# A change to a kernel

A Trainium2 kernel in Tile. Each change is traced through the code before it is run; then its result is given, and at the end why.

## The reference

~~~python
import numpy as np
import jax
import jax.numpy as jnp
def _softmax(x, axis=-1):
    return jax.nn.softmax(x, axis=axis)
def _gelu(x):
    return jax.nn.gelu(x, approximate=True)
def _silu(x):
    return jax.nn.silu(x)
def _sigmoid(x):
    return jax.nn.sigmoid(x)
def _layernorm(x, axis=-1, eps=1e-5):
    m = jnp.mean(x, axis=axis, keepdims=True)
    v = jnp.var(x, axis=axis, keepdims=True)
    return (x - m) / jnp.sqrt(v + eps)
def _scatter_add(tgt, idx, src, axis=0):
    return tgt.at[idx].add(src)
def _segment_sum(src, seg, n):
    return jax.ops.segment_sum(src, seg, n)
kernel_name = 'mk_adj_preln_d1_adj_256_c98efe'
def setup_inputs(seed: int = 0):
    np.random.seed(seed)
    _w = jnp.asarray
    def _rec_inputs():
        import jax
        import jax.numpy as jnp
        _gk = jax.random.key(seed)
        x = 7.22e-05 + 1 * jax.random.normal(jax.random.fold_in(_gk, 1), (32, 512, 256), jnp.float32)
        _w = (1.0 + jnp.arange(512, dtype=jnp.float32)) ** -0.5
        _w = _w / _w.mean()
        _pij = jnp.clip(0.0625 * _w[:, None] * _w[None, :], 0.0, 1.0)
        _a = jax.random.uniform(jax.random.fold_in(_gk, 2), (32, 512, 512)) < _pij
        _a = jnp.logical_or(_a, jnp.swapaxes(_a, -1, -2))
        _a = jnp.logical_or(_a, jnp.eye(512, dtype=bool))
        _af = _a.astype(jnp.float32)
        adj = _af
        return x, adj
    x, adj = _rec_inputs()
    def _L0_gnn_setup():
        import jax, jax.numpy as jnp
        import numpy as np
        from jax import lax
        DIM = 256
        EPS = 1e-05
        def _bn(h, g, b, m, v):
            scale = g / jnp.sqrt(v + EPS)
            return h * scale[None, :, None] + (b - m * scale)[None, :, None]
        def _conv1d(h, w, pad):
            return lax.conv_general_dilated(h, w, window_strides=(1,), padding=[(pad, pad)], dimension_numbers=('NCH', 'OIH', 'NCH'))
        key = jax.random.key(seed)
        ks = jax.random.split(key, 16)
        bs, n, d = (16, 2048, DIM)
        s = 0.05
        return {'x': jax.random.normal(ks[0], (bs, n, d), jnp.float32), 'mask': jnp.ones((bs, n, n), jnp.float32), 'w_se': jax.random.normal(ks[1], (3, d), jnp.float32) * s, 'b_se': jnp.zeros((3,), jnp.float32), 'conv1_w': jax.random.normal(ks[2], (d, d, 1), jnp.float32) * s, 'bn1_g': jnp.ones((d,), jnp.float32), 'bn1_b': jnp.zeros((d,), jnp.float32), 'bn1_m': jnp.zeros((d,), jnp.float32), 'bn1_v': jnp.ones((d,), jnp.float32), 'conv2_w': jax.random.normal(ks[3], (d, d, 17), jnp.float32) * s, 'bn2_g': jnp.ones((d,), jnp.float32), 'bn2_b': jnp.zeros((d,), jnp.float32), 'bn2_m': jnp.zeros((d,), jnp.float32), 'bn2_v': jnp.ones((d,), jnp.float32), 'w_msg': jax.random.normal(ks[4], (d, d), jnp.float32) * s, 'b_msg': jnp.zeros((d,), jnp.float32), 'w_ih': jax.random.normal(ks[5], (3 * d, 2 * d), jnp.float32) * s, 'b_ih': jnp.zeros((3 * d,), jnp.float32), 'w_hh': jax.random.normal(ks[6], (3 * d, d), jnp.float32) * s, 'b_hh': jnp.zeros((3 * d,), jnp.float32)}
    _L0_gnn_all = _L0_gnn_setup()
    _L0_gnn_in = {k: v for k, v in _L0_gnn_all.items() if k in ('w_se', 'b_se', 'conv1_w', 'bn1_g', 'bn1_b', 'bn1_m', 'bn1_v', 'conv2_w', 'bn2_g', 'bn2_b', 'bn2_m', 'bn2_v', 'w_msg', 'b_msg', 'w_ih', 'b_ih', 'w_hh', 'b_hh', )}
    del _L0_gnn_all
    return {
        "x": x,
        "adj": adj,
        "L0_gnn_w_se": _L0_gnn_in["w_se"],
        "L0_gnn_b_se": _L0_gnn_in["b_se"],
        "L0_gnn_conv1_w": _L0_gnn_in["conv1_w"],
        "L0_gnn_bn1_g": _L0_gnn_in["bn1_g"],
        "L0_gnn_bn1_b": _L0_gnn_in["bn1_b"],
        "L0_gnn_bn1_m": _L0_gnn_in["bn1_m"],
        "L0_gnn_bn1_v": _L0_gnn_in["bn1_v"],
        "L0_gnn_conv2_w": _L0_gnn_in["conv2_w"],
        "L0_gnn_bn2_g": _L0_gnn_in["bn2_g"],
        "L0_gnn_bn2_b": _L0_gnn_in["bn2_b"],
        "L0_gnn_bn2_m": _L0_gnn_in["bn2_m"],
        "L0_gnn_bn2_v": _L0_gnn_in["bn2_v"],
        "L0_gnn_w_msg": _L0_gnn_in["w_msg"],
        "L0_gnn_b_msg": _L0_gnn_in["b_msg"],
        "L0_gnn_w_ih": _L0_gnn_in["w_ih"],
        "L0_gnn_b_ih": _L0_gnn_in["b_ih"],
        "L0_gnn_w_hh": _L0_gnn_in["w_hh"],
        "L0_gnn_b_hh": _L0_gnn_in["b_hh"],
    }
def reference(x, adj, L0_gnn_w_se, L0_gnn_b_se, L0_gnn_conv1_w, L0_gnn_bn1_g, L0_gnn_bn1_b, L0_gnn_bn1_m, L0_gnn_bn1_v, L0_gnn_conv2_w, L0_gnn_bn2_g, L0_gnn_bn2_b, L0_gnn_bn2_m, L0_gnn_bn2_v, L0_gnn_w_msg, L0_gnn_b_msg, L0_gnn_w_ih, L0_gnn_b_ih, L0_gnn_w_hh, L0_gnn_b_hh):
    import jax
    import jax.numpy as jnp
    def _L0_gnn_ref(x, mask, w_se, b_se, conv1_w, bn1_g, bn1_b, bn1_m, bn1_v, conv2_w, bn2_g, bn2_b, bn2_m, bn2_v, w_msg, b_msg, w_ih, b_ih, w_hh, b_hh):
        import jax, jax.numpy as jnp
        import numpy as np
        from jax import lax
        DIM = 256
        EPS = 1e-05
        def _bn(h, g, b, m, v):
            scale = g / jnp.sqrt(v + EPS)
            return h * scale[None, :, None] + (b - m * scale)[None, :, None]
        def _conv1d(h, w, pad):
            return lax.conv_general_dilated(h, w, window_strides=(1,), padding=[(pad, pad)], dimension_numbers=('NCH', 'OIH', 'NCH'))
        d = x.shape[-1]
        xc = jnp.transpose(x, (0, 2, 1))
        h = _bn(_conv1d(xc, conv1_w, 0), bn1_g, bn1_b, bn1_m, bn1_v)
        h = jax.nn.relu(h)
        h = _bn(_conv1d(h, conv2_w, 8), bn2_g, bn2_b, bn2_m, bn2_v)
        x_conv = jnp.transpose(jax.nn.relu(h + xc), (0, 2, 1))
        s = x @ w_se.T + b_se
        sq = jnp.sum(s * s, axis=-1)
        dist = sq[:, :, None] + sq[:, None, :] - 2.0 * jnp.einsum('bnd,bmd->bnm', s, s)
        A = jnp.exp(-dist) * mask
        msg = jax.nn.relu(x @ w_msg.T + b_msg)
        x_nmp = jnp.einsum('bnm,bmd->bnd', A, msg)
        x_in = jnp.concatenate([x_conv, x_nmp], axis=-1)
        gi = x_in @ w_ih.T + b_ih
        gh = x @ w_hh.T + b_hh
        gi_r, gi_z, gi_n = (gi[..., :d], gi[..., d:2 * d], gi[..., 2 * d:])
        gh_r, gh_z, gh_n = (gh[..., :d], gh[..., d:2 * d], gh[..., 2 * d:])
        r = jax.nn.sigmoid(gi_r + gh_r)
        z = jax.nn.sigmoid(gi_z + gh_z)
        nn_ = jnp.tanh(gi_n + r * gh_n)
        return (1.0 - z) * nn_ + z * x
    h = jnp.maximum(_layernorm(x, axis=-1), 0.0)
    x = x + _L0_gnn_ref(h, adj, L0_gnn_w_se, L0_gnn_b_se, L0_gnn_conv1_w, L0_gnn_bn1_g, L0_gnn_bn1_b, L0_gnn_bn1_m, L0_gnn_bn1_v, L0_gnn_conv2_w, L0_gnn_bn2_g, L0_gnn_bn2_b, L0_gnn_bn2_m, L0_gnn_bn2_v, L0_gnn_w_msg, L0_gnn_b_msg, L0_gnn_w_ih, L0_gnn_b_ih, L0_gnn_w_hh, L0_gnn_b_hh)
    return x
~~~

## The kernel

This version passes the check below. Parts that the changes do not touch are left out, as marked.

~~~python
from contextlib import ExitStack
import concourse.bass as bass
import concourse.tile as tile
from concourse import mybir
from concourse.masks import make_identity
from concourse._compat import with_exitstack
F32 = mybir.dt.float32
BF16 = mybir.dt.bfloat16
AF = mybir.ActivationFunctionType
ALU = mybir.AluOpType
PSUM = bass.MemoryType.PSUM
P = 128
# ... lines 13 to 16 left out
    ("bn1_g", 2), ("bn2_g", 2), ("bn1_b", 2), ("bn2_b", 2),
    ("bn1_m", 2), ("bn2_m", 2), ("bn1_v", 2), ("bn2_v", 2),
    ("b_ih", 6), ("b_hh", 6),
]
_COL = {}
_NCOL = 0
for _n, _w in _VECS:
    _COL[_n] = _NCOL
    _NCOL += _w
from itertools import islice
# ... lines 27 to 33 stand in the diff
TURNED = 8
LEAD = 9
LONE = 6
HALF = 256
ORDER = (3, 0, 4, 2, 1)
GSCALE = (0.5, -0.5, -1.0 / 6.0, 1.0 / 6.0, 1.0)
@with_exitstack
def kernel_body(
    ctx: ExitStack,
    tc: tile.TileContext,
    x: bass.AP,
    adj: bass.AP,
    vecs: bass.AP,
    b_se: bass.AP,
    b_msg: bass.AP,
    w_se: bass.AP,
    w_msg: bass.AP,
    conv1_w: bass.AP,
    conv2_w: bass.AP,
    w_ih: bass.AP,
    w_hh: bass.AP,
    out: bass.AP,
):
    nc = tc.nc
    B, N, D = x.shape
    NT = N // P
    ND = D // P
    NH, NZ, RV = ND * UG, 2 * ND * UG, ND * (UG + 1)
    def sizes(g):
        nu = STARTS[g + 1] - STARTS[g]
        return nu, ND * nu, 2 * ND * nu, ND * (nu + 1)
    now = 0.0
    LAG = 0.17
    BUSY = 0.5
    HAND = 0.04
    MADE, BORN = {}, {}
    def region(a):
        step = a.ap[0][0]
        size = 1 + sum((c - 1) * s for s, c in a.ap[1:])
        if a.tensor.name in ON_PSUM:
            return 0, P, 0, N
# ... lines 75 to 81 stand in the diff
                yield k, end
    def released(name):
        return max([BORN.get(name, 0.0), *MADE.get(name, {}).values()])
    def done(*tiles):
        at = 0.0
        for a in tiles:
            for k, end in met(a.tensor.name, region(a)):
                if k[4]:
                    at = max(at, end + HAND)
        return at
    def after(who, outs, ins):
# ... lines 93 to 97 left out
        for a in outs:
            at = max(at, BORN.get(a.tensor.name, 0.0))
# ... lines 100 to 112 left out
    class Pool:
        def __init__(self, pool, bufs, on_dram=False, on_psum=False):
# ... lines 115 to 117 left out
        def tile(self, shape, dtype, **more):
            t = self.pool.tile(shape, dtype, **more)
            self.made.append(t.tensor.name)
            BORN[t.tensor.name] = self.born
            if self.on_psum:
                ON_PSUM.add(t.tensor.name)
            if self.on_dram:
                ON_DRAM.add(t.tensor.name)
            elif "name" in more:
                ring = self.rings.setdefault(more["name"], [])
                n = more.get("bufs", self.bufs)
                if len(ring) >= n:
                    BORN[t.tensor.name] = released(ring[-n]) + HAND
                ring.append(t.tensor.name)
            return t
        def over(self):
            return max(map(released, self.made)) + HAND
        def free(self, name, bufs=None):
            ring, n = self.rings.get(name, []), bufs or self.bufs
            return released(ring[-n]) + HAND if len(ring) >= n else 0.0
    ON_DRAM, ON_PSUM = set(), set()
    def pool_of(where, name, bufs, **more):
        pool = where.enter_context(tc.tile_pool(name=name, bufs=bufs, **more))
        return Pool(pool, bufs, more.get("space") == bass.MemoryType.DRAM, more.get("space") == PSUM)
    const = pool_of(ctx, "const", 1)
    front = pool_of(ctx, "front", 2)
    cv = pool_of(ctx, "cv", 1)
    dram = pool_of(ctx, "dram", 1, space=bass.MemoryType.DRAM)
# ... lines 146 to 151 left out
    def elements(t):
        n = 1
        for k in t.shape[1:]:
# ... lines 155 to 157 left out
    class Engine:
# ... lines 159 to 161 left out
        def dma_start(self, dst, src, **more):
            run = 4 * min(dst.ap[-1][1], src.ap[-1][1])
            name = "P" if self.name == "POOL" else "H"
            lanes = LANES.setdefault(name, [0.0] * 8)
            at = max(self.free, after("DMA", [dst], [src]), lanes[0])
# ... lines 167 to 172 left out
            flow = (self.free + (2.6 if name == "P" else 1.85), 4 * elements(dst) * dst.shape[0] / rate)
            FLOW.append(flow)
# ... lines 175 to 208 left out
        now = max(now, after("PE", [out], ins)) + took
        more = 0.15 if took < 0.1 and elements(out) > P else 0.0
        note("PE", [out], ins, now + 0.163 + more)
    def matmul(ps, lhsT, rhs, **more):
        nonlocal narrow
        few = lhsT.shape[0] < 32
        on_pe(ps, [lhsT, rhs], (0.065 if few else max(0.2235, 0.005 + elements(ps) / 600.0)) + 0.1 * (few != narrow))
        narrow = few
        nc.tensor.matmul(ps, lhsT, rhs, **more)
# ... lines 218 to 226 left out
        nc.tensor.matmul(ps, a, identb, start=True, stop=True)
# ... lines 228 to 252 left out
    def settle_stores():
        while STORES:
            STORES.pop(0)()
    XS, HT, HB, HR, HR_AT, HG, XN, XR = {}, {}, {}, {}, {}, {}, {}, {}
# ... lines 257 to 262 left out
    begun = told = 0
# ... lines 264 to 273 left out
    def load(b, xs=None):
# ... lines 275 to 277 left out
        NORM_AT[b] = done(XS[b])
    def row_free():
        return len(HTS) < 2 or not (HTS[-2] in HR or HTS[-2] is None and turning)
# ... lines 281 to 283 left out
    def load_row(b):
        if b not in HR and row_free():
            HTS.append(b)
            settle_stores()
            HR[b] = front.tile([P, ND, N], F32, name="hT", bufs=2)
            sp.dma_start(HR[b], HD[b])
            HR_AT[b] = done(HR[b])
    def load_graph(b):
        if b < B and b not in HG and begun > b:
            settle_stores()
            HG[b] = front.tile([P, ND, N], F32, name="hTg", bufs=1)
            sp.dma_start(HG[b], HD[b])
    def load_gates(b):
        if b >= B or b in HB:
            return
        settle_stores()
        HB[b] = late.tile([P, ND, N], F32, name="hTb", bufs=2)
        sp.dma_start(HB[b], HD[b])
        HB_AT[b] = done(HB[b])
    def load_conv(b):
        if b < B and b not in XC and evacuated.get(b, 1e9) <= now:
            XC[b] = late.tile([P, ND, N], F32, name="xconv", bufs=2)
            sp.dma_start(XC[b], CD[b])
            XC_AT[b] = done(XC[b])
    def residual(b):
        if b not in XC or b in RES or now < max(XC_AT.get(b, 1e9), HB_AT.get(b, 1e9)):
            return
        dve.tensor_tensor(XC[b], XC[b], HB[b], op=ALU.add)
# ... lines 312 to 316 left out
    def load_sums(b):
        if b < B and b not in XN:
            settle_stores()
# ... lines 320 to 322 left out
            XN_AT[b] = done(XN[b])
    prep_ctx = ExitStack()
    prep = pool_of(prep_ctx, "prep", 1)
# ... lines 326 to 329 left out
    w1 = const.tile([P, ND, D], F32, name="w1")
    sp.dma_start(w1, conv1_w)
    wraw = prep.tile([P, ND, 2, 3, 3, D], F32, name="wraw")
    pool.memset(wraw[:, :, 0, 0, 0, :], 0.0)
    wflat = wraw.rearrange("p i a b c o -> p i (a b c) o")
    wmsg = const.tile([P, ND, D + 3], F32, name="wmsg")
    bmsg = const.tile([P, D + 3], F32, name="bmsg")
# ... lines 337 to 342 left out
    def rsqrt(dst, var):
        n = dst.shape[-1]
        t = front.tile([P, 4], F32, name="veps")
        dve.tensor_scalar(t[:, :n], var, EPS, None, op0=ALU.add)
# ... lines 347 to 351 left out
    def bn_affine(rs):
# ... lines 353 to 355 left out
        dve.tensor_tensor(sc, g, rs, op=ALU.mult)
        t = const.tile([P, 2 * ND], F32, name="bn_t")
        dve.tensor_tensor(t, m, sc, op=ALU.mult)
        dve.tensor_tensor(sh, bb, t, op=ALU.subtract)
# ... lines 360 to 362 left out
        return h1[:, : Q * sizes(g)[3]].rearrange("p (q i v) -> p q i v", q=Q, i=ND)
    def zeros(g):
        at = input_of(g)
        for b in range(B + 1):
            v = U * b - STARTS[g]
            if 0 <= v <= sizes(g)[0]:
                pool.memset(at[:, : Q if v == sizes(g)[0] else LEAD, :, v : v + 1], 0.0)
                if v > 0:
                    pool.memset(at[:, Q - 1 : Q, :, v - 1 : v], 0.0)
    zeros(0)
# ... lines 373 to 385 stand in the diff
                m = self.masks[b, c] = front.tile([P, N], F32, name="m_sb", bufs=4)
                rows = adj[b].rearrange("(k i) m -> i k m", i=32)
                if b < TURNED:
                    sp.dma_start(m, adj[b, c * P : (c + 1) * P, :])
                for g in range(P // 32 if b >= TURNED else 0):
                    at = c * P + 32 * g
                    sp.dma_start(
                        m[32 * g : 32 * g + 32, :].rearrange("i (k j) -> i k j", j=32),
                        rows[:, :, at : at + 32],
# ... lines 395 to 397 left out
    def norm(b):
        xs = XS[b]
        st = front.tile([P, NT, 6], F32, name="st")
        mv = front.tile([P, NT, 2], F32, name="mv")
        rstd = front.tile([P, NT], F32, name="rstd")
        shift = front.tile([P, NT], F32, name="shift")
        step = NT // 2 if b == 0 else NT
        for c in range(NT):
# ... lines 406 to 409 left out
            if c % 2:
                yield done(rstd) + 0.3 if c == NT - 1 and b != 1 else 0.0
        for c0 in range(0, NT, step):
            k = slice(c0, c0 + step)
            dve.scalar_tensor_tensor(
                shift[:, k], mv[:, k, 0], -1.0, rstd[:, k], op0=ALU.mult, op1=ALU.mult
            )
            if b != 1:
                scaled.add(b)
            yield dve.free + 0.2 if b != 1 else 0.0
            for c in range(c0, c0 + step):
                if b == 0 and c % 2:
                    dve.tensor_scalar(
                        xs[:, c, :], xs[:, c, :], rstd[:, c : c + 1], shift[:, c : c + 1],
                        op0=ALU.mult, op1=ALU.add,
# ... lines 425 to 427 left out
                act.activation(
                    xs[:, c, :], xs[:, c, :], AF.Identity if b < TURNED else AF.Relu,
                    bias=shift[:, c : c + 1], scale=rstd[:, c : c + 1],
                )
                if c % 2 and c < NT - 1:
                    yield act.free + LAG if b != 1 else 0.0
    def norm_some(b):
        if now < NORM_AT[b] or b in scaled and act.free > now + BUSY:
            return False
        NORM_AT[b] = next(NORMS[b], NORM_AT[b])
        if NORMS[b].gi_frame is None:
# ... lines 439 to 441 left out
    def norm_t(b, d):
        xn = XS[b]
        if d == 0:
            settle_stores()
            HT[b] = front.tile([P, ND, N], F32, name="hT", bufs=2)
        ps = bank()
        for c in range(NT):
            turn(ps[:, c * P : (c + 1) * P], xn[:, c, d * P : (d + 1) * P])
        act.activation(HT[b][:, d, :], ps, AF.Relu)
        if d == ND - 1:
            XS.pop(b)
            if b < DIRECT:
                HG[b] = HT[b]
            store_at(act.free + 0.4, HD[b], HT[b])
    def conv1(g, b, o):
        hT = HT[b] if g == 0 else HR[b]
        v0, at = U * b - STARTS[g], input_of(g)
# ... lines 459 to 461 left out
        ps = bank()
# ... lines 463 to 467 left out
        parts = [
            (slice(LEAD, Q), first, full - first, Q * first),
            (slice(0, LEAD), max(first, 1), min(last + 1, U) - max(first, 1), Q * max(first, 1) - LEAD),
        ]
        for q, v, k, n in parts:
            src = bass.AP(ps.tensor, ps.offset + n - n0, [ps.ap[0], (1, LEAD), (Q, k)])
            act.activation(
                at[:, q, o, v0 + v : v0 + v + k], src, AF.Relu,
                bias=bn1_sh[:, o : o + 1], scale=bn1_sc[:, o : o + 1],
            )
        if last == U:
            act.activation(
                at[:, LEAD : LEAD + N - Q * full, o, v0 + full], ps[:, Q * full - n0 : n1 - n0],
                AF.Relu, bias=bn1_sh[:, o : o + 1], scale=bn1_sc[:, o : o + 1],
            )
    def fives(src, n, rv, new, again=None):
        flat = src.rearrange("p q e -> p (q e)")
        def get(k, some=n):
            return src[:, k : k + 3 * some - 2 : 3, :]
        def sub(dst, a, b):
            if n == 2 and a > 2:
                dve.tensor_tensor(dst, over(a), get(b) if b < 3 else over(b), op=ALU.subtract)
                return
            some = n if a < 3 else n - 1
            dve.tensor_tensor(dst[:, :some, :], get(a, some), get(b, some), op=ALU.subtract)
            if a > 2:
                at = [src[:, 3 * n - 3 + b, :], flat[:, (b - 3) * rv + 1 : (b - 2) * rv + 1]]
                dve.tensor_tensor(
                    dst[:, some, :], flat[:, (a - 3) * rv + 1 : (a - 2) * rv + 1], at[b > 2],
                    op=ALU.subtract,
                )
        def over(k):
            e = src[:, k, :]
            return bass.AP(e.tensor, e.offset, [e.ap[0], (1 - 3 * rv, 2), (1, rv)])
        def less2(dst, a, b):
            dve.scalar_tensor_tensor(dst, a, -2.0, b, op0=ALU.mult, op1=ALU.add)
        d1 = new()
        sub(d1, 3, 1)
        yield d1
        t = new()
        sub(t, 2, 0)
        yield None
        less2(t, t, d1)
        yield t
        if not again:
            t = new()
        sub(t, 4, 2)
        yield None
        less2(t, d1, t)
        yield t
        f2 = new()
        sub(f2, 3, 2)
        yield None
        t = new()
# ... lines 522 to 525 left out
        less2(f2, get(1), f2)
        yield f2
    def fives_alone(src, n, rv, t):
        flat = src.rearrange("p q e -> p (q e)")
        def each(op, ks):
            for m, some in ((slice(0, n - 1), None), (n - 1, flat)):
                def part(k):
                    if k is None:
                        return t[:, m, :]
                    if some is None or k < 3:
                        return src[:, k : k + 3 * n - 5 : 3, :] if some is None else src[:, 3 * n - 3 + k, :]
                    return flat[:, (k - 3) * rv + 1 : (k - 2) * rv + 1]
                op(t[:, m, :], *[part(k) for k in ks])
        def whole(op, ks):
            op(t, *[t if k is None else src[:, k : k + 3 * n - 2 : 3, :] for k in ks])
        def minus(a, b):
            op = lambda dst, x, y: dve.tensor_tensor(dst, x, y, op=ALU.subtract)
            (each if max(k for k in (a, b) if k is not None) > 2 else whole)(op, (a, b))
        def times(by):
            op = lambda dst, x, y: dve.scalar_tensor_tensor(dst, x, by, y, op0=ALU.mult, op1=ALU.add)
            def run(a, b):
                (each if max(k for k in (a, b) if k is not None) > 2 else whole)(op, (a, b))
# ... lines 548 to 554 left out
        ):
            for k, (op, a, b) in enumerate(steps):
                op(a, b)
                yield t if k == len(steps) - 1 else None
    def phases(name, n, rv, bufs):
        t = cv.tile([P, n * RV], F32, name=name, bufs=bufs)
        return t[:, : n * rv].rearrange("p (q e) -> p q e", e=rv)
    def x1_of(where, rv):
        t = where.tile([P, 6 * RV], F32, name="x1", bufs=1)
        return t[:, : 6 * rv].rearrange("p (q e) -> p q e", e=rv)
    def operands(g):
        rv = sizes(g)[3]
        h = h1[:, : Q * rv].rearrange("p (q e) -> p q e", q=Q)
        if g == 0:
            more = iter([cv, prep] * 2)
            firsts = fives(h, 6, rv, lambda: x1_of(next(more), rv), again=True)
        else:
            firsts = fives_alone(h, 6, rv, x1_of(cv, rv))
        for x1 in firsts:
            yield None
            if x1 is not None:
                yield from fives(x1, 2, rv, lambda: phases("x2", 2, rv, 6))
    def ends(x2, rv):
        xd = phases("xd", 2, rv, 2)
        d0 = x2[:, 0, :]
        d02 = bass.AP(d0.tensor, d0.offset, [d0.ap[0], (1, 2), (1, rv)])
        dve.tensor_tensor(
            xd, d02, x2[:, 1:2, :].to_broadcast([P, 2, rv]), op=ALU.subtract
# ... lines 583 to 602 stand in the diff
    FIRST_FAST = 0
    W_BASE, taken = [], 0
    def new_w():
        nonlocal taken
        taken += 1
        return cv.tile([P, ND, D], F32, name="w", bufs=RING)
    def store_w(dst, src):
        later(act.free + 0.3, lambda: pool.dma_start(dst, src))
    def store_sum(dst, a, b):
        def first():
            end = pool.dma_start(dst, a)
            later(end + 4.0, lambda: pool.dma_start(dst, b, accum_op=ALU.add))
# ... lines 615 to 658 stand in the diff
                WS.append(w)
                W_AT.append(act.free + LAG)
                yield 0.0
    def weights_again():
        for m in range(25, 25 * NG):
            W_BASE.append(taken)
            w = {}
            for k in (1,) if m % 25 == LONE else (2, 0, 1):
                yield
                w[k] = new_w()
                sp.dma_start(w[k], WD[m % 25][:, k])
            WS.append(w)
            W_AT.append(done(*(w.values() if isinstance(w, dict) else [w])))
    again = weights_again()
    def load_weights(done):
        while len(WS) >= 25 and taken < done + RING and next(again, 0) is None:
# ... lines 675 to 679 left out
    def sum_all(to=1e9):
        nonlocal summed_to
        while SUMS and summed_to < to:
            summed_to += 1
            SUMS.pop(0)[1]()
    def summed(g):
        nonlocal read
        y = None
        _, nh, nz, _ = sizes(g)
        def columns(name, **more):
            return cv.tile([P, NZ], F32, name=name, **more)[:, :nz]
        def add(dst, a, b, op=ALU.add):
            SUMS.append((sums_at, lambda: dve.tensor_tensor(dst, a, b, op=op)))
        def onto(f, z, op=ALU.add):
            SUMS.append((
                sums_at, lambda: dve.tensor_tensor(y[:, :, f], y[:, :, f], z, op=op)
            ))
        def more(dst, a, k, b, op=ALU.add):
            SUMS.append((
                sums_at, lambda: dve.scalar_tensor_tensor(dst, a, k, b, op0=ALU.mult, op1=op)
            ))
        def both(dst, ps):
            nonlocal bank_at, sums_at
            if len(ps) == 1:
                act.activation(dst, ps[0], AF.Copy)
            else:
                for k, half in enumerate(ps):
                    n = half.shape[-1]
                    act.activation(dst[:, k * n : (k + 1) * n], half, AF.Copy)
# ... lines 709 to 711 left out
        for j1 in ORDER:
# ... lines 713 to 722 left out
            add(z[:, 0, :], z[:, 0, :], n3)
# ... lines 724 to 732 left out
            add(n2, n1, n2, ALU.subtract)
            more(n1, n1, 2.0, n2, ALU.subtract)
            add(zends, zends, n1[:, None, :].to_broadcast([P, 2, nz]))
            more(z[:, 1, :], n3, 2.0, n2)
            read = summed_to + len(SUMS)
            if j1 == 3:
                def first(z=z):
                    nonlocal y
                    y = cv.tile([P, 9 * NZ], F32, name="y")[:, : 9 * nz].rearrange("p (e f n) -> p e f n", e=3, f=3)
                    for f in range(3):
                        later(dve.free + 0.1, lambda f=f: act.activation(
                            y[:, :, f], z, AF.Copy, scale=float(1 << f)
                        ))
                SUMS.append((None, first))
            elif j1 in (0, 4):
                onto(j1 // 2, z)
            else:
                for f in range(3):
                    onto(f, z, ALU.subtract if (f, j1) == (1, 2) else ALU.add)
        SUMS.append((sums_at, lambda: EVAC.extend(
            (dve.free + 0.3, y, g, b, o) for b in batches(g) for o in range(ND)
# ... lines 754 to 756 left out
    def batches(g):
        return range(STARTS[g] // U, (STARTS[g + 1] - 1) // U + 1)
    def evacuate():
# ... lines 760 to 763 left out
        nu, nh, _, _ = sizes(g)
        v0 = U * b - STARTS[g]
        first, last = max(0, -v0), min(U, nu - v0)
        c = o * nu + v0 + first
        ys = y.rearrange("p e f (h n) -> p (e f) h n", h=2)
        if g == 0 and b < 2:
# ... lines 770 to 772 left out
            for dst, src in (
                (XC[b][:, o, : Q * full].rearrange("p (u h k) -> p k h u", h=2, k=9), ys[:, :, :, c : c + full]),
                (XC[b][:, o, Q * full :], ys[:, : N - Q * full, 0, c + full]),
            ):
                act.activation(
                    dst, src, AF.Identity, bias=bn2_sh[:, o : o + 1], scale=bn2_sc[:, o : o + 1]
# ... lines 779 to 783 left out
        act.activation(
            part.rearrange("p (u h k) -> p k h u", h=2, k=9),
            ys[:, :, :, c : c + last - first],
            AF.Identity, bias=bn2_sh[:, o : o + 1], scale=bn2_sc[:, o : o + 1],
        )
        PARTS.append(1e9)
# ... lines 790 to 805 left out
    def all_operands():
        for g in range(NG):
            yield from operands(g)
    xs = all_operands()
    def operand_some():
# ... lines 811 to 815 left out
        got = next(xs)
        if got is not None:
            X2.append(got)
            X_AT.append(dve.free + LAG)
# ... lines 820 to 823 left out
    def prepare_some():
# ... lines 825 to 827 left out
        prepare_at = next(prepare)
        return True
    def convolution():
        nonlocal at_product, cps, wide, in_product, pair
        def product(ps, *terms, clear=(True, True)):
            for o in range(ND):
                pairs = [
                    (w[k][:, i, o * P : (o + 1) * P], t[:, at + i * (nu + 1) : at + i * (nu + 1) + nu])
                    for k, t, at in terms
                    for i in range(ND)
                ]
                for n, (lhsT, rhs) in enumerate(pairs):
                    matmul(
                        ps[:, o * nu : (o + 1) * nu], lhsT, rhs,
                        start=(n == 0 and clear[o]), stop=(n == len(pairs) - 1),
                        skip_group_check=True,
                    )
        done = None
        def hand():
            nonlocal done, in_product
            in_product = False
            if done is not None:
                got, done = done, None
                sums.send(got)
        for g in range(NG):
            sums = summed(g)
            next(sums)
            nu, nh, nz, rv = sizes(g)
            if g == 1:
                first_ctx.close()
                cps = pool_of(ctx, "cps2", 1, space=PSUM)
                pair = [cps.tile([P, N], F32, name=f"ps_c{k}") for k in range(2)]
                matmul(pair[1][:, :NH], ident, h1[:, :NH], start=True, stop=True)
                wide = True
            for n in range(25):
                at_product = m = 25 * g + n
# ... lines 864 to 869 stand in the diff
                    late_pools()
                yield lambda: len(X2) > m and len(WS) > m
                for k in (m, m + 1):
                    if 25 <= k < len(X2) and k not in XD and k % 25 != LONE:
                        XD[k] = ends(X2[k], sizes(k // 25)[3])
                        X_AT[k] = dve.free + LAG
                yield max(X_AT[m], W_AT[m], bank_at if g > 0 else 0.0)
                if exp_waits:
                    yield lambda: not exp_waits
                    yield bank_at
# ... lines 880 to 890 stand in the diff
                    if n == LONE:
                        for k in range(2):
                            product(ps[k], (1, x2[:, 1 - k, :], k), clear=(True, False))
                    else:
                        product(ps[0], (2, x2[:, 1, :], 0), clear=(True, False))
                        act.activation(ps[1], ps[0], AF.Copy)
                        yield act.free + LAG
                        load_weights(W_BASE[m] + 1)
                        for k in range(2):
                            product(ps[k], (k, XD[m][:, k, :], 0), clear=(False, False))
                        del XD[m]
                WS[m] = X2[m] = None
                done = ps if g > 0 else [ps]
                if g > 0:
                    later(now + 0.3, hand)
                at_product = m + 1
                yield now
                if g > 0:
                    yield lambda: done is None
            hand()
    def late_pools():
# ... lines 912 to 914 left out
        late.born = prep.over()
        whh = late.tile([P, ND, 3 * D], F32, name="whh")
        wih = late.tile([P, 2 * ND, 3 * D], F32, name="wih")
        sp.dma_start(whh, w_hh)
        sp.dma_start(wih, w_ih)
        wsum = late.tile([P, 3, 3, D], F32, name="wsum")
        tsum = [
            [late.tile([P, n, HALF], F32, name=f"t{k}_{j}") for j, n in enumerate((2, 1, 1))]
# ... lines 923 to 925 left out
    def weight_sums():
        for k, w in enumerate((whh, wih[:, :ND], wih[:, ND:])):
            a11, a12 = w[:, 0, :D], w[:, 1, :D]
            a21, a22 = w[:, 0, D : 2 * D], w[:, 1, D : 2 * D]
            s1, s2, s4 = (wsum[:, k, j, :] for j in range(3))
            dve.tensor_tensor(s1, a21, a22, op=ALU.add)
            dve.tensor_tensor(s2, s1, a11, op=ALU.subtract)
            dve.tensor_tensor(s4, a12, s2, op=ALU.subtract)
            dve.tensor_tensor(a21, a11, a21, op=ALU.subtract)
# ... lines 935 to 938 left out
    def data_sums(b):
        for source, steps in enumerate(((0, 1), (2,))):
            step = T_STEP.get((b, source), 0)
# ... lines 942 to 945 left out
            if sums_free[n > 1] != b or (HB_AT, RES, XN_AT)[k].get(b, 1e9) > now:
# ... lines 947 to 949 left out
            if n == 0:
                dve.tensor_tensor(
                    t13, t[:, :, HALF:], t[:, 0, :].rearrange("p (h n) -> p h n", h=2),
                    op=ALU.subtract,
                )
            elif n == 1:
                dve.tensor_tensor(t2[:, 0], t[:, 1, HALF:], t13[:, 0], op=ALU.subtract)
            else:
                dve.tensor_tensor(t4[:, 0], t[:, 1, :HALF], t2[:, 0], op=ALU.subtract)
            T_STEP[b, source] = step + 1
            if k > 0:
                T_AT[b, n, source] = dve.free + 0.3
    def messages(b, msg, c):
        ps = bank()[:, : D + 3]
        matmul_sum(ps, [(HG[b][:, i, c * P : (c + 1) * P], wmsg[:, i, :]) for i in range(ND)])
        dve.tensor_tensor(msg[:, c, : D + 3], ps, bmsg, op=ALU.add)
        if c % 2:
# ... lines 967 to 972 stand in the diff
        parts = front.tile([P, NT, 3, 4], BF16, name="parts", bufs=1)
        dve.scalar_tensor_tensor(sq[:, :, :3], s, -1.0, s, op0=ALU.mult, op1=ALU.mult)
        dve.tensor_reduce(v[:, :, 3:4], sq[:, :, :3], axis=mybir.AxisListType.X, op=ALU.add)
        dve.tensor_copy(parts[:, :, 0, :], v)
        dve.tensor_tensor(sq, v, parts[:, :, 0, :], op=ALU.subtract)
        dve.tensor_copy(parts[:, :, 1, :], sq)
        dve.tensor_tensor(parts[:, :, 2, :], sq, parts[:, :, 1, :], op=ALU.subtract)
        dve.tensor_copy(
            augl[:, :, :27].rearrange("p c (k m i) -> p c k m i", k=3, i=3),
            parts[:, :, None, :, :3].to_broadcast([P, NT, 3, 3, 3]),
        )
        dve.tensor_copy(
            augr[:, :, 0, :27].rearrange("p c (k m i) -> p c k m i", k=3, i=3),
# ... lines 986 to 991 stand in the diff
        ps = bank()
        turn_parts(ps[:, :P], gr.augl.rearrange("p c k -> p (c k)"))
        act.activation(gr.left, ps[:, :P], AF.Copy)
        ps = bank()
        for c in range(NT):
            turn_parts(ps[:, c * P : (c + 1) * P], gr.augr[:, c].rearrange("p r k -> p (r k)"))
        act.activation(gr.rightb, ps, AF.Copy)
    def kernel_exp(at, msg):
        nonlocal exp_waits
# ... lines 1001 to 1006 left out
        for c in range(NT):
            k = slice(32 * c, 32 * c + 30)
            matmul(
                pss[c], gr.left[k, :], gr.rightb[k, :], start=True, stop=True,
                tile_position=(32 * c, 0),
            )
        for c in range(NT):
            act.activation(at[:, c, :], pss[c], AF.Exp, scale=2.0, bias=msg[:, c, D + 3 :])
    def masked(b, at, c):
        if (b, c) not in gr.masks:
            gr.ask(NT * b + c + 1 - gr.asked)
        if b < TURNED:
            m, ps = gr.masks.pop((b, c)), bank()
            for k in range(NT):
                turn(ps[:, k * P : (k + 1) * P], m[:, k * P : (k + 1) * P])
            part = at[:, :, c * P : (c + 1) * P]
            dve.tensor_tensor(part, ps.rearrange("p (k n) -> p k n", k=NT), part, op=ALU.mult)
            later(now + 1.0, lambda: gr.ask(1))
            return
        dve.transpose(gr.right, gr.masks.pop((b, c)))
        if c > 0:
            gr.ask(1)
        dve.tensor_tensor(at[:, c, :], gr.right, at[:, c, :], op=ALU.mult)
    def gather(b, msg, at, d):
        ps = bank()
        matmul_sum(ps, [(msg[:, c, d * P : (d + 1) * P], at[:, c, :]) for c in range(NT)])
        sums = gr.right if d == 0 else at[:, 0, :]
        act.activation(sums, ps, AF.Copy)
# ... lines 1035 to 1037 left out
    def blocks(t, rows, o):
        for g in range(P // 32):
            at = o * P + 32 * g
            sp.dma_start(
                t[32 * g : 32 * g + 32, :].rearrange("i (k j) -> i k j", j=32),
                rows[:, :, at : at + 32],
# ... lines 1044 to 1048 left out
    def begin(b):
        nonlocal begun, turning
        if b >= TURNED:
# ... lines 1052 to 1055 left out
            yield done(XD_[b])
# ... lines 1057 to 1059 left out
            yield max(done(xb), front.free("hT", 2))
            yield row_free
            HTS.append(None)
            settle_stores()
            HT[b] = front.tile([P, ND, N], F32, name="hT", bufs=2)
            turning = True
            for o in range(ND):
                dve.transpose(HT[b][:, o, :], xb[:, o, :])
# ... lines 1068 to 1070 left out
            pool.dma_start(HD[b], HT[b])
            begun, turning = b + 1, False
# ... lines 1073 to 1080 left out
        HTS.append(None)
        turning = True
        for d in range(ND):
            yield gps.free("ps_g")
            norm_t(b, d)
            if d == ND - 1:
                begun, turning = b + 1, False
                if b < 2 or G <= b < TURNED - 1:
                    load(b + (G if b < 2 else 2))
            yield now
    def rows(g, b):
        nonlocal made, made_at
        for o in range(ND):
            yield gps.free("ps_g")
            conv1(g, b, o)
            if o == ND - 1 and b == batches(g)[-1]:
                made, made_at = g + 1, act.free + LAG
            yield now
        HT.pop(b, None)
# ... lines 1100 to 1152 left out
    def gates(b):
# ... lines 1154 to 1167 left out
        def products(ps, o, g, ks, then=None, of=None, clear=True):
            sources = ((whh, 0), (wih, 0), (wih, ND))
            of = of or ks
            for k in ks:
                w, at = sources[k]
                for i in range(ND):
                    matmul(
                        ps, w[:, at + i, cols(o, g)], hT[:, i, :] if k == 0 else x_in[2 * k - 2 + i],
                        start=(clear and k == of[0] and i == 0), stop=(k == of[-1] and i == ND - 1),
                        skip_group_check=True,
# ... lines 1178 to 1220 left out
        def store(y, o, s):
            for g in range(P // 32):
                at = slice(32 * g, 32 * g + 32)
                dst = OB[b][:, s.start // 32 : s.stop // 32, o * P + 32 * g : o * P + 32 * g + 32]
                src = y[at, s].rearrange("i (k j) -> i k j", j=32)
# ... lines 1226 to 1254 left out
        def unit(o):
# ... lines 1256 to 1273 left out
            halves, r_made = [], []
# ... lines 1275 to 1300 left out
            if fast:
# ... lines 1302 to 1406 left out
                def new(k, i, end, ps_h=ps_h, o=o):
                    matmul(
                        ps_h, wih[:, k * ND + i, cols(o, 2)], x_in[2 * k + i],
                        start=False, stop=end, skip_group_check=True,
                    )
# ... lines 1412 to 1421 left out
            if not fast:
# ... lines 1423 to 1425 left out
                if o == 0:
                    ps_h = acc.tile([P, N], F32, name="ps_acc")
                    yield from products(ps_h, o, 2, (0,), lambda: hidden_half(ps_h))
                    yield lambda: RES.get(b, 1e9) < 1e9
                    yield RES[b]
                    x_in.extend([XC[b][:, i, :] for i in range(ND)] + [XN[b][:, d, :] for d in range(ND)])
                yield from products(ps_r, o, 0, (1, 2), reset, (0, 2))
                if ps_h is None and not is_last(o):
                    ps_h = acc.tile([P, N], F32, name="ps_acc")
                    yield from products(ps_h, o, 2, (0,), lambda: hidden_half(ps_h))
                if ps_h is not None:
                    reset_later(ps_h)
                else:
                    parts = []
                    for s in (slice(0, N - P), slice(N - P, N)):
                        ps = acc.tile([P, N], F32, name="ps_acc")
                        parts.append((ps, s))
                        for i in range(ND):
                            matmul(
                                ps[:, s], whh[:, i, cols(o, 2)], hT[:, i, s],
                                start=(i == 0), stop=(i == ND - 1), skip_group_check=True,
# ... lines 1447 to 1452 left out
                yield from products(ps_z, o, 1, (0, 1, 2), update)
            if o == 0:
                load_gates(b + 1)
            if not is_last(o):
                reset_hidden()
                yield hidden_at
                yield from products(
# ... lines 1460 to 1463 left out
            for ps, s in parts:
                for j in range(2 * ND):
                    matmul(
                        ps[:, s], wih[:, j, cols(o, 2)], x_in[j][:, s],
                        start=False, stop=(j == 2 * ND - 1), skip_group_check=True,
# ... lines 1469 to 1472 left out
        for o in range(ND):
            yield from unit(o)
    turn_of = 0
    def sum_some():
        if not SUMS:
            return False
        if EVAC if SUMS[0][0] is None else SUMS[0][0] > max(now, dve.free) + 0.1:
# ... lines 1480 to 1482 left out
    def norm_ahead():
        for b in list(NORMS)[:2]:
            if begun > 0 and (b < G or told >= b - 4) and norm_some(b):
# ... lines 1486 to 1503 left out
    def fill(lean=False):
        while LATER and LATER[0][0] <= now:
# ... lines 1506 to 1514 left out
        while not lean and dve.free < now + 1.5 and background():
            pass
    def all_graphs():
        for b in range(B):
            yield from graph(b)
    def all_begins():
        for b in range(G, B):
            yield lambda: b in XS and not rows_wait
            yield from begin(b)
    rows_wait = turning = False
    def all_rows():
# ... lines 1526 to 1533 stand in the diff
                    freed >= g - 1 and begun > b and not turning and at_product >= 25 * g - 4
                    and (b in HR or row_free())
                )
                if b == batches(g)[0]:
                    zeros(g)
                rows_wait = True
                yield front.free("hT", 2) - 0.5
                yield lambda: row_in(b)
                if b + 1 in batches(g) and b + 1 < begun:
                    later(max(now + 2.5, front.free("hT", 2) - 0.5), lambda b=b: load_row(b + 1))
                yield HR_AT[b]
                yield from rows(g, b)
                del HR[b]
                rows_wait = b + 1 in HR
    def all_gates():
        yield lambda: late is not None
        for b in range(B):
            yield from gates(b)
    streams = {
        "rows": (all_rows(), 1e9, -2.0),
# ... lines 1554 to 1601 left out
    now = max(5.0, done(ident))
    keep_warm(16)
    load(0)
    while 0 in NORMS:
        NORM_AT[0] = next(NORMS[0], -1.0)
# ... lines 1607 to 1610 left out
    for _ in range(NT // 2):
        NORM_AT[1] = next(NORMS[1])
    bn1_sc, bn1_sh, bn2_sc, bn2_sh = bn_affine(bn_rs)
    brz = const.tile([P, 2 * ND], F32, name="brz")
    dve.tensor_tensor(
        brz, vec[:, _COL["b_ih"] : _COL["b_ih"] + 2 * ND], vec[:, _COL["b_hh"] : _COL["b_hh"] + 2 * ND],
        op=ALU.add,
    )
    dve.tensor_scalar(brz, brz, 0.5, None, op0=ALU.mult)
    bn = const.tile([P, ND], F32, name="bn")
    dve.tensor_scalar(
        bn, vec[:, _COL["b_hh"] + 2 * ND : _COL["b_hh"] + 3 * ND], 0.5, None, op0=ALU.mult
# ... lines 1623 to 1625 left out
    for b in (2, 3):
        at = (b - 2) * NT * D
        load(b, spare[:, at : at + NT * D].rearrange("p (c d) -> p c d", d=D))
    sp.dma_start(wmsg[:, :, :D], w_msg)
    sp.dma_start(wmsg[:, :, D:], w_se)
# ... lines 1631 to 1667 left out
_OUT = ((32, 512, 256), "float32")
# ... lines 1669 to 1673 left out
def kernel(**inputs):
# ... lines 1675 to 1696 left out
    for name, a in sent.items():
        a = _np.ascontiguousarray(a)
        arrays[f"in_{name}_dram"] = a
        args.append(nc.dram_tensor(f"in_{name}_dram", a.shape, _mybir.dt.from_np(a.dtype), kind="ExternalInput").ap())
    shape, dtype = _OUT
    args.append(nc.dram_tensor("out_0_dram", shape, _mybir.dt.from_np(_np.dtype(dtype)), kind="ExternalOutput").ap())
# ... lines 1703 to 1706 left out
~~~

## The check

Each version is built for the chip and then run in the instruction-level simulator with its race detector on. The run must end, and the outputs must be finite and agree with the reference within bounds. A version can fail by a data race, a semaphore race, a deadlock, NaN or inf, wrong values, a read of memory that it has not written, or a refusal by the build. The simulator fills memory that was never written with NaN and refuses most reads of bytes that still belong to an earlier tile. Tile gives a tile its slot at its first write; tiles of one tag take their slots in the order in which the code first writes them, while other ready work may be reordered; a deadlock over slots is found when the kernel is built.

## Change 1, to the kernel above

~~~diff
--- before.py
+++ after.py
@@ -27,7 +27,7 @@
 G = 4
 U = 29
 Q = 18
-STARTS = (0, 116, 252, 388, 523, 658, 793, 928)
+STARTS = (0, 87, 228, 368, 508, 648, 788, 928)
 NG = len(STARTS) - 1
 UG = max(j - i for i, j in zip(STARTS, STARTS[1:]))
 PER = (STARTS[-1] - STARTS[1]) / (NG - 1) / U
@@ -75,7 +75,8 @@
         if a.tensor.name in ON_DRAM or step == 0:
             return 0, 1, a.offset, a.offset + size + step * (a.ap[0][1] - 1)
         p, f = divmod(a.offset, step)
-        return p, p + a.ap[0][1], f, f + size
+        n = 2 if a.dtype == BF16 else 4
+        return p, p + a.ap[0][1], n * f, n * (f + size)
     def met(name, r):
         for k, end in MADE.get(name, {}).items():
             if k[0] < r[1] and r[0] < k[1] and k[2] < r[3] and r[2] < k[3]:
@@ -373,13 +374,14 @@
     class Graphs:
         def __init__(self):
             self.masks, self.asked = {}, 0
-            self.augr = front.tile([P, NT, 4, 32], BF16, name="augr", bufs=1)
+            self.right = front.tile([P, N], F32, name="right", bufs=1)
+            halves = self.right.bitcast(BF16)
+            self.augr = halves[:, :N].rearrange("p (c r k) -> p c r k", c=NT, r=4)
+            self.rightb = halves[:, N:]
             self.augl = front.tile([P, NT, 32], BF16, name="augl", bufs=1)
             pool.memset(self.augr, 0.0)
             pool.memset(self.augl, 0.5)
             self.left = front.tile([P, P], BF16, name="left", bufs=1)
-            self.rightb = front.tile([P, N], BF16, name="rightb", bufs=1)
-            self.right = front.tile([P, N], F32, name="right", bufs=1)
         def ask(self, more):
             for k in range(self.asked, min(self.asked + more, NT * B)):
                 b, c = k // NT, k % NT
@@ -583,20 +585,28 @@
         )
         return xd
     WD = [dram.tile([P, 3, ND, D], F32, name=f"wd{n}") for n in range(25)]
-    def taps_of(get, new, inplace):
+    def taps_of(src, new, inplace, parts):
+        def get(k, s):
+            return src[:, s, k] if len(src.shape) == 4 else src[:, s, :, k]
         t = new()
-        dve.scalar_tensor_tensor(t, get(1), 2.0, get(0), op0=ALU.mult, op1=ALU.add)
-        dve.scalar_tensor_tensor(t, get(2), 4.0, t, op0=ALU.mult, op1=ALU.add)
+        for s in parts:
+            dve.scalar_tensor_tensor(t[:, s], get(1, s), 2.0, get(0, s), op0=ALU.mult, op1=ALU.add)
+            dve.scalar_tensor_tensor(t[:, s], get(2, s), 4.0, t[:, s], op0=ALU.mult, op1=ALU.add)
+            yield None
         yield t
-        yield get(0)
-        yield get(2)
+        yield get(0, slice(0, 2 * ND))
+        yield get(2, slice(0, 2 * ND))
         t = new()
-        dve.tensor_tensor(t, get(0), get(1), op=ALU.subtract)
-        dve.tensor_tensor(t, t, get(2), op=ALU.add)
+        for s in parts:
+            dve.tensor_tensor(t[:, s], get(0, s), get(1, s), op=ALU.subtract)
+            dve.tensor_tensor(t[:, s], t[:, s], get(2, s), op=ALU.add)
+            yield None
         yield t
-        s = t if inplace else new()
-        dve.scalar_tensor_tensor(s, get(1), 2.0, t, op0=ALU.mult, op1=ALU.add)
-        yield s
+        u = t if inplace else new()
+        for s in parts:
+            dve.scalar_tensor_tensor(u[:, s], get(1, s), 2.0, t[:, s], op0=ALU.mult, op1=ALU.add)
+            yield None
+        yield u
     WS, W_AT = [], []
     RING = 6
     PLAIN = 1
@@ -615,44 +625,34 @@
         later(act.free + 0.3, first)
     def weights_first():
         nonlocal copies
-        outer = [
-            taps_of(
-                lambda k, i=i: wraw[:, i, :, :, k, :],
-                lambda i=i: prep.tile([P, 2, 3, D], F32, name=f"g{i}", bufs=1),
-                True,
+        outer = taps_of(
+            wraw.rearrange("p i a b c o -> p (i a) b c o"),
+            lambda: prep.tile([P, 2 * ND, 3, D], F32, name="g", bufs=1),
+            True, (slice(0, ND), slice(ND, 2 * ND)),
+        )
+        yield done(wraw) - 2.0
+        for j1 in ORDER:
+            g = next(outer)
+            while g is None:
+                yield 0.0
+                g = next(outer)
+            inner = taps_of(
+                g, lambda: prep.tile([P, 2 * ND, D], F32, name="gg", bufs=2),
+                False, (slice(0, 2 * ND),),
             )
-            for i in range(ND)
-        ]
-        for j1 in ORDER:
-            g = []
-            for i, o in enumerate(outer):
-                if j1 == ORDER[0]:
-                    yield done(wraw) - 2.0
-                g.append(next(o))
-                yield 0.0
-            inner = [
-                taps_of(
-                    lambda k, i=i: g[i][:, :, k, :],
-                    lambda i=i: prep.tile([P, 2, D], F32, name=f"gg{i}", bufs=2),
-                    False,
-                )
-                for i in range(ND)
-            ]
             for j2 in ORDER:
-                gg = []
-                for i in range(ND):
-                    gg.append(next(inner[i]))
+                gg = next(inner)
+                while gg is None:
                     yield 0.0
+                    gg = next(inner)
                 copies = True
                 yield dve.free + 0.1
                 copies = False
                 W_BASE.append(taken)
                 w = [new_w(), new_w()]
                 for k in range(2):
-                    for i in range(ND):
-                        act.activation(
-                            w[k][:, i, :], gg[i][:, k, :], AF.Copy, scale=GSCALE[j1] * GSCALE[j2]
-                        )
+                    half = gg.rearrange("p (i a) o -> p i a o", a=2)[:, :, k, :]
+                    act.activation(w[k], half, AF.Copy, scale=GSCALE[j1] * GSCALE[j2])
                     store_w(WD[len(WS)][:, k], w[k])
                 if len(WS) != LONE:
                     store_sum(WD[len(WS)][:, 2], w[0], WD[len(WS)][:, 1])
@@ -864,6 +864,8 @@
                 if n == 6:
                     yield lambda: not EVAC
                 load_weights(W_BASE[m] if m < len(W_BASE) else taken)
+                if m == 4:
+                    yield lambda: begun >= G
                 if m == 24:
                     yield lambda: len(WS) >= 25
                 if late is None and len(WS) >= 25 and len(X2) >= 25 and begun >= TURNED and gathered >= DIRECT and prep.over() <= now + 1.0:
@@ -880,11 +882,20 @@
                 w, x2 = WS[m], X2[m]
                 if g == 0:
                     ps = cps.tile([P, N], F32, name="ps_c")[:, :nz]
-                    d0, d1, d2 = (x2[:, 0, :], 0), (x2[:, 1, :], 0), (x2[:, 0, :], 1)
-                    product(ps[:, :nh], *[(0, *d0)][n == LONE :], (1, *d1))
-                    hand()
-                    yield now
-                    product(ps[:, nh:], *[(0, *d1)][n == LONE :], (1, *d2))
+                    for o in range(ND):
+                        pairs = [(k, i) for k in range(n == LONE, 2) for i in range(ND)]
+                        for k, i in pairs:
+                            t = x2[:, k, i * (nu + 1) : i * (nu + 1) + nu]
+                            matmul(
+                                bass.AP(ps.tensor, ps.offset + o * nu, [ps.ap[0], (nh, 2), (1, nu)]),
+                                w[k][:, i, o * P : (o + 1) * P],
+                                bass.AP(t.tensor, t.offset, [t.ap[0], (1 - rv if k else rv, 2), (1, nu)]),
+                                start=(k, i) == pairs[0], stop=(k, i) == pairs[-1],
+                                skip_group_check=True,
+                            )
+                        if o == 0:
+                            hand()
+                            yield now
                 else:
                     in_product = True
                     ps = [bank_[:, :nh] for bank_ in pair]
@@ -967,6 +978,7 @@
             m = msg[:, c - 1 : c + 1, :D]
             later(dve.free + 0.3, lambda: act.activation(m, m, AF.Relu))
     def factors(msg):
+        settle_stores()
         augl, augr, v = gr.augl, gr.augr, msg[:, :, D:]
         s = v[:, :, :3]
         sq = front.tile([P, NT, 4], F32, name="sq", bufs=1)
@@ -986,6 +998,7 @@
             parts[:, :, :, None, :3].to_broadcast([P, NT, 3, 3, 3]),
         )
         dve.tensor_copy(augr[:, :, 0, 27:30], parts[:, :, :, 3])
+        dve.memset(augr[:, :, 0, 30:], 0.0)
         dve.tensor_copy(augr[:, :, 1:, :], augr[:, :, :1, :].to_broadcast([P, NT, 3, 32]))
     def factors_t():
         settle_stores()
@@ -1526,8 +1539,9 @@
         nonlocal rows_wait
         for b in range(G):
             yield from begin(b)
-            yield done(HT[b])
-            yield from rows(0, b)
+            if b in batches(0):
+                yield done(HT[b])
+                yield from rows(0, b)
         for g in range(1, NG):
             for b in batches(g):
                 yield lambda: (
~~~

### Trace

1. The hunks, in order.
   - `STARTS` gets new group edges. This changes `UG`, `NH`, `NZ`, `RV`, `batches(g)` and every tile sized by them.
   - `region` now counts bytes, with BF16 as 2.
   - `Graphs` makes `augr` and `rightb` BF16 views of the F32 tile `right`. Two `front` tags disappear.
   - `taps_of` works on both `i` at once, in `parts`. `weights_first` uses tags `g` (bufs 1) and `gg` (bufs 2), and issues one ACT copy per `w[k]`.
   - `convolution` gets a wait at `m == 4`, and the g = 0 products use two-run operands.
   - `factors` adds `settle_stores()` and a memset of columns 30 and 31.
   - `all_rows` runs `rows(0, b)` only for `b in batches(0)`.

2. Group sizes. nu is 87, 141, 140, 140, 140, 140, 140, so `UG` = 141 (was 136), `NH` = 282, `NZ` = 564, `RV` = 284. Does any PSUM tile overflow? At g = 0, nz = 4·87 = 348 of 512. At g > 0, `pair` uses nh = 282 of 512. One matmul stays in one 2 KiB bank, as the Trainium skill's PSUM page requires.

3. Space. `h1` and `y` grow by 720 bytes per partition each, six `x2` slots by 480 together, the two `x1` tiles by 240 each and two `xd` slots by 160; the `columns` tiles add some more. Dropping `augr` and `rightb` returns 2048. Tags `g` and `gg` hold 12288 and 8192 bytes, as the four old tags did together. The full total cannot be formed, since many tiles are left out; the net growth is small.

4. Batches. `batches(0)` = 0..2, since 86 // 29 = 2; `batches(1)` = 3..7, since 227 // 29 = 7. Is batch 3's row still convolved? `conv1` takes `HR[b]` for g > 0, and `load_row` reads `HD[3]`. The store in `norm_t` is deferred, but `load_row` calls `settle_stores()` before its DMA, and the stream demands `begun > b`. So the store precedes the load in code.
   `zeros(0)` hits v = 0, 29, 58, 87, and 87 takes the `Q` branch. For g = 2, b = 7: v0 = 203 − 228 = −25, first = 25. Old edges also fell inside batches, even at unit 1 (523 = 18·29 + 1), so this form is not new.

5. `HT[3]` is no longer popped. Does this pin a slot? Python keeps the handle, but slot release follows accessors: the store and, if `b < DIRECT`, the messages. `HR[3]` and `HR[4]` come only after `at_product >= 21`. The graph lines that order the messages are left out, so the exact margin is not visible.

6. The `m == 4` gate. `begun >= G` needs `begin(3)`, which the rows stream reaches after `rows(0, 2)`. Its printed waits are on `gps.free`, none on `at_product`. The convolution yields a lambda, so other streams run on, and no cycle shows. Batches 2 and 3 are loaded into `spare`, whose allocation is left out. Formerly all four begins preceded `made = 1`; now products may start earlier, and the gate restores the order before `y` is created, because `first()` for `j1 == 3` needs five products.

7. `taps_of`, outer. `wraw` viewed as (i a) is [P, 4, 3, 3, D], so `get(k, s)` is `src[:, s, :, k]`, [P, 2, 3, D], matching the old `wraw[:, i, :, :, k, :]`. Non-None yields are t, get0, get2, t, u: five, matching ORDER (3, 0, 4, 2, 1). Each `None` is passed over by the `while`.
   Is `t` fully written before the yield? `parts` are 0:2 and 2:4, and both run first. For u in place, the inner loop over j1 = 2 has been issued before `next(outer)` overwrites t. The second `g` tile reuses a bufs 1 slot after j1 = 3's readers, all earlier in code.

8. Inner. A four-dim `g` gives `src[:, s, k]`, [P, 4, D]. The ring `gg` of 2 holds t, t', u: u takes the first t's slot, whose two copies precede it, and u reads t' in the other slot. `half` is [P, ND, D] with a = k, the old `gg[i][:, k, :]`. Scale unchanged.

9. g = 0 products. The output AP starts at o·87 with steps (174, 2), (1, 87): the two halves. For k = 0 the moving AP is x2[0] then, at step rv = 176, x2[1]: old d0 and d1. For k = 1 it is x2[1] then, at step 1 − 176, x2[0] shifted by 1: old d1 and d2. Weights pair as before: w0·d0 + w1·d1, and w0·d1 + w1·d2.
   At n = 6, `range(True, 2)` leaves k = 1 alone, as `[n == LONE :]` did. The highest element for k = 1, i = 1 is 88 + 1 + 86 = 175, inside rv.
   Does the second `start` destroy data? `first_mm` clears bits of the bank, not data, and all four matmuls of o = 0 have been issued before o = 1 starts; the PE completes matmuls in program order. No group is open across the clear.
   `region` gives a negative size for the step 1 − rv, but that feeds the time estimate. `over` already gives DVE such a step. The moving operand is a start plus step/count pairs, and dim 0 steps one row.

10. Shared `right`. Order in one graph: `factors` writes `augr`, `factors_t` reads it and writes all 512 BF16 columns of `rightb`, `kernel_exp` reads `rightb`, then `masked` and `gather` write `right`. `augr` is BF16 elements 0..511 and `rightb` 512..1023, disjoint. Does scratch survive into the next batch's factors? Columns 0:27, 27:30 and now 30: of row 0 are written, then rows 1: copy all 32. Nothing stale remains.
   Could the next `factors` overwrite sums before their store is issued? `factors` begins with `settle_stores()`, which empties `STORES`; the line queueing that store is left out. `all_graphs` runs batches one after another, so no `gather` of an earlier batch follows. Hardware ordering between views rests on Tile's tracking of one tile.

11. `region` in bytes is applied to every non-PSUM, non-DRAM access alike, so comparisons stay consistent. It changes estimated times.

12. Weighing. No certain fault was found. The riskiest new access is the write of `augr` over the previous batch's sums in `right`; `settle_stores()` at the head of `factors`, with the memset of `30:`, closes it. What remains open is SBUF space and left-out stream ordering around `spare` and `hT`, gated by `yield lambda: begun >= G`. The forecast is a pass.

Verdict before the run: it passes the check (chance of passing: 79 in 100).

### Result

The version passed the check.

## Why change 1 passed

A near version produced NaN or inf:

~~~text
NonfiniteError: right_262 has 12 nan elements, 0.0244140625%
~~~

From that version to this one:

~~~diff
--- before.py
+++ after.py
@@ -999,4 +999,5 @@
         )
         dve.tensor_copy(augr[:, :, 0, 27:30], parts[:, :, :, 3])
+        dve.memset(augr[:, :, 0, 30:], 0.0)
         dve.tensor_copy(augr[:, :, 1:, :], augr[:, :, :1, :].to_broadcast([P, NT, 3, 32]))
     def factors_t():
~~~

The easiest place to break is `augr`. It is now a BF16 view of `right`, `self.augr = halves[:, :N]`, and that F32 tile also takes sums from `gather` (`sums = gr.right if d == 0`). The other copies in `factors` write only columns 0:27 and 27:30 of row 0. Columns 30 and 31 would keep bits of an old sum.

`dve.memset(augr[:, :, 0, 30:], 0.0)` clears them before the copy to rows `1:`. In the kernel before the change, `augr` had a tile of its own, zeroed once by `pool.memset(self.augr, 0.0)`, and nothing else wrote columns 30 and 31 of row 0.

The near version differs only by that memset. Its 12 NaN at 0.0244140625% means 49152 elements, and 128·4·3·32 = 49152 is the shape of `augr[:, :, 1:, :]`. So the message likely names that copy: 4 NaN patterns in row 0, each copied three times. Halves of an F32 number read as BF16 can be NaN.

The deciding rule comes from the code, with the message as witness. `kernel_exp` takes rows `slice(32 * c, 32 * c + 30)`, so those columns reach none of its products; harm on a chip from the near version is doubtful (not run).

The trace in hindsight. The forecast was right. Step 10 decided it: it lists "27:30 and now 30:" and finds nothing stale before the copy to rows `1:`, which is the point the near version's message marks.

Step 5 is false in "`HT[3]` is no longer popped": `rows` ends with `HT.pop(b, None)`, and batch 3 goes through it in group 1, so the handle is dropped later.

The pass settles, for the checker, the open doubts about space in step 3, the slots in step 5 and the queued store in step 10. Steps 3, 5 and 10 rested partly on left-out lines.

To carry over. When a tile that relied on a one-time clear becomes a view of scratch that other code rewrites, list every column read and check that each is written again on every pass, padding included.
